# A change to a kernel

A Trainium2 kernel in raw Bass. Each change is traced through the code before it is run; then its result is given, and at the end why.

## The inputs

From the reference program:

~~~python
kernel_name = 'mk_hybrid_d1_jaxref_r8_a1f707'
~~~

The reference program's inputs, by name, type and shape:

~~~text
L0_attn_a_x: float32 [8, 512, 128]
L0_attn_a_Wq: float32 [128, 128]
L0_attn_a_Wk: float32 [128, 128]
L0_attn_a_Wv: float32 [128, 128]
L0_attn_a_g_scale: float32 []
L0_attn_b_Wq: float32 [128, 1024]
L0_attn_b_Wk: float32 [128, 1024]
L0_attn_b_Wv: float32 [128, 1024]
L0_attn_b_Wo: float32 [1024, 128]
L0_attn_b_rel_bias_table: float32 [32, 16]
L0_ffn_w_router: float32 [128, 8]
L0_ffn_w1: float32 [8, 128, 512]
L0_ffn_b1: float32 [8, 512]
L0_ffn_w2: float32 [8, 512, 128]
L0_ffn_b2: float32 [8, 128]
~~~

## The kernel

This version passes the check below. Parts that the changes do not touch are left out, as marked.

~~~python
import math
from contextlib import ExitStack
import numpy as np
import concourse.bass as bass
from concourse import mybir
F32 = mybir.dt.float32
F32R = mybir.dt.float32r
BF16 = mybir.dt.bfloat16
I32 = mybir.dt.int32
ALU = mybir.AluOpType
ACT = mybir.ActivationFunctionType
AX = mybir.AxisListType
P = 128
B, S, D = 8, 512, 128
TB = S // P
NT = B * TB
N_TOK = B * S
HEADS = 16
DA = D // HEADS
# ... lines 20 to 22 left out
GROUPS = HEADS // 4
HID = 512
HC = HID // P
E_N, TOPK = 8, 2
CAP = int(1.5 * 4 * 256 * TOPK / E_N)
CT = CAP // P
N_SLOT = E_N * CAP
ROW = D + 2
# ... lines 31 to 33 left out
BUCKETS = 32
REL = 1024
WREL = S + (TB - 1) * P
COPIES = 16
# ... lines 38 to 40 left out
    def __init__(self, sem, per, primed=True):
        self.sem, self.per, self.base = sem, per, self.BASE if primed else 0
# ... lines 43 to 46 left out
def prime(eng):
    while Signal.made:
        eng.sem_inc(Signal.made.pop().sem, Signal.BASE)
def wait(eng, signal, b, k):
    eng.wait_ge(signal.sem, signal.at(b, k))
class Chain:
    def __init__(self, eng, sem):
        self.eng, self.sem, self.n = eng, sem, 0
# ... lines 55 to 57 left out
    def hold(self):
        self.eng.wait_ge(self.sem, self.n)
# ... lines 60 to 64 left out
        self.step = Signal(sem(f"ln_step_{tag}"), 2 * TB)
# ... lines 66 to 69 left out
    return dict(stats=sb(f"ln_stats_{tag}", [P, TB, 6]), moments=sb(f"ln_moments_{tag}", [P, TB, 2]),
                var=sb(f"ln_vareps_{tag}", [P, TB]), rstd=sb(f"ln_r_{tag}", [P, TB]))
# ... lines 72 to 75 left out
class Router:
# ... lines 77 to 84 left out
    def __init__(self, nc, g, sb, sem, f, x, held, xT, bufs=1):
# ... lines 86 to 92 left out
        self.rows = [own(f"rows{n}", [P, TOPK, TB, ROW]) for n in range(bufs)]
        self.xT = xT
# ... lines 95 to 99 left out
        self.before = own("before", [P, TB + 1, E_N])
# ... lines 101 to 106 left out
        self.step = Signal(sem(f"r_step{f}"), self.SLOTS)
        self.pow_done = Signal(sem(f"r_pow{f}"), 1)
        self.turn_ps, self.logit_ps, self.count_ps = [Signal(sem(f"r_{n}{f}"), 1) for n in ("turn", "logits", "counts")]
        self.ex_ready = Signal(sem(f"r_ex{f}"), 1)
        self.copied = Signal(sem(f"r_copied{f}"), 1)
        self.scattered = Signal(sem(f"r_scattered{f}"), 16 * TOPK * TB, primed=False)
# ... lines 113 to 133 left out
    def norm_moments(self, dve, b):
        V = self.nc.vector
        wait(dve, self.step, b, self.STATS)
        dve.sem_inc(self.g["passed"], 1)
# ... lines 138 to 149 left out
    def copy_turned(self, dve, b, turned):
        wait(dve, self.turn_ps, b, 1)
        self.nc.vector.tensor_copy(self.xT[:, :], turned).then_inc(self.step.sem, 1)
# ... lines 153 to 158 left out
    def pick(self, dve, b, k):
        V, step = self.nc.vector, self.step
        values, at = ((self.ex, self.FIRST), (self.ex2, self.SECOND))[k]
        if k == 0:
            wait(dve, self.ex_ready, b, 1)
        V.tensor_reduce(self.m[:, k, :], values[:, :, :], AX.X, ALU.max).then_inc(step.sem, 1)
        wait(dve, step, b, at)
        V.tensor_tensor(self.eq[:, :, :], values[:, :, :], self.per_tile(self.m[:, k, :]), ALU.is_equal).then_inc(step.sem, 1)
        wait(dve, step, b, at + 1)
        V.tensor_tensor(self.rank[:, :, :], self.eq[:, :, :], self.per_expert(self.rev[:, :]), ALU.mult).then_inc(step.sem, 1)
        wait(dve, step, b, at + 2)
        V.tensor_reduce(self.wm[:, :], self.rank[:, :, :], AX.X, ALU.max).then_inc(step.sem, 1)
        wait(dve, step, b, at + 3)
        V.tensor_tensor(self.oh[:, k, :, :], self.per_expert(self.rev[:, :]), self.per_tile(self.wm[:, :]),
                        ALU.is_equal).then_inc(step.sem, 1)
        wait(dve, step, b, at + 4)
        if k == 0:
            V.scalar_tensor_tensor(out=self.ex2[:, :, :], in0=self.oh[:, 0, :, :], scalar=-2.0, in1=self.ex[:, :, :],
                                   op0=ALU.mult, op1=ALU.add).then_inc(step.sem, 1)
            wait(dve, step, b, at + 5)
    def run_counts(self, dve, b):
        V, step = self.nc.vector, self.step
# ... lines 181 to 185 left out
    def select(self, dve, b):
        for k in range(TOPK):
            self.pick(dve, b, k)
        self.run_counts(dve, b)
    def weigh(self, dve, b):
        V, step = self.nc.vector, self.step
# ... lines 192 to 195 left out
        V.tensor_tensor(self.rows[b % self.bufs][:, :, :, D], self.m[:, :, :], self.rtot[:, :].unsqueeze(1).to_broadcast([P, TOPK, TB]),
                        ALU.mult).then_inc(step.sem, 1)
        V.tensor_copy(self.rows[b % self.bufs][:, :, :, D + 1].bitcast(I32),
                      self.token_no[:, bass.ds(b * TB, TB), 0].unsqueeze(1).to_broadcast([P, TOPK, TB])).then_inc(step.sem, 1)
    def take_counts(self, dve, b, counts):
        V, step = self.nc.vector, self.step
        wait(dve, self.count_ps, b, 1)
        V.tensor_scalar(self.over[:, :, :], counts, float(CAP), float(2 * N_SLOT), ALU.is_ge, ALU.mult).then_inc(step.sem, 1)
        V.tensor_tensor(self.place[:, :, :], counts, self.per_expert(self.base[:, :]), ALU.add).then_inc(step.sem, 1)
    def address(self, dve, b):
        V, step = self.nc.vector, self.step
# ... lines 207 to 209 left out
        V.tensor_tensor(self.prod[:, :, :, :], self.oh[:, :, :, :],
                        self.place[:, :, :].unsqueeze(1).to_broadcast([P, TOPK, TB, E_N]), ALU.mult).then_inc(step.sem, 1)
# ... lines 212 to 215 left out
    def locate(self, dve, b, counts):
        self.weigh(dve, b)
        self.take_counts(dve, b, counts)
        self.address(dve, b)
    def turn(self, pe, b, turned, free):
        wait(pe, self.step, b, self.ROWS)
        free()
        for i in range(TB):
            last = self.nc.tensor.transpose(turned[:, i * P:(i + 1) * P], self.rows[b % self.bufs][:, 0, i, 0:D], self.g["ident"][:, :])
        last.then_inc(self.turn_ps.sem, 1)
    def logits(self, pe, b, out, free):
# ... lines 227 to 229 left out
        for i in range(TB):
            last = self.nc.tensor.matmul(out[:, i * E_N:(i + 1) * E_N], self.xT[:, i * P:(i + 1) * P], self.w[:, :],
                                         start=True, stop=True)
        last.then_inc(self.logit_ps.sem, 1)
    def counts(self, pe, b, out, free):
# ... lines 235 to 240 left out
    def exps(self, act, b):
        wait(act, self.step, b, self.SHIFTED)
        self.nc.scalar.activation(self.ex[:, :, :], self.shifted[:, :, :], ACT.Exp).then_inc(self.ex_ready.sem, 1)
# ... lines 244 to 247 left out
    def copy_rows(self, pool, b):
        wait(pool, self.step, b, self.ROWS)
        pool.sem_inc(self.g["passed_pool"], 1)
        self.nc.gpsimd.tensor_copy(self.rows[b % self.bufs][:, 1, :, 0:D], self.rows[b % self.bufs][:, 0, :, 0:D]).then_inc(self.copied.sem, 1)
    def scatter(self, pool, b, pieces=range(TOPK * TB)):
        wait(pool, self.copied, b, 1)
        wait(pool, self.step, b, self.SLOTS)
        pool.sem_inc(self.g["passed_pool"], 1)
        for piece in pieces:
            k, t = piece // TB, piece % TB
            self.nc.gpsimd.indirect_dma_start(
                self.g["slots"][self.f], bass.IndirectOffsetOnAxis(ap=self.slot[b % self.bufs][:, k, t:t + 1], axis=0),
                self.rows[b % self.bufs][:, k, t, :], None, bounds_check=N_SLOT - 1, oob_is_err=False).then_inc(self.scattered.sem, 16)
# ... lines 261 to 294 stand in the diff
        inv_sum = sb("inv_sum", [P, TB, 4])
        o_norm = sb("o_norm", [P, TB, 4, DA])
        zeros = sb("zeros", [P, TB * D])
        gs = sb("gs", [P, 1])
        gneg = sb("gneg", [P, 1])
        gbound = sb("gbound", [P, 1])
        score_ps = [ps(f"score_ps{n}", 2 * S) for n in range(2)]
        aux_ps = ps("aux_ps", 2 * S)
        o_ps = ps("o_ps", S)
        t_ps = ps("t_ps", S)
        w_in, w_ps, w_ready = sem("wa_in"), sem("wa_ps"), sem("wa_ready")
# ... lines 306 to 312 stand in the diff
        xT_ps = Signal(sem("xT_ps_a"), 1)
        xT_ready = Signal(sem("xT_ready_a"), 1)
        qk_ps = Signal(sem("qk_ps"), 1)
        v_ps = Signal(sem("v_ps"), 1)
        sq_ready = Signal(sem("sq_ready"), 1)
        v_staged = Signal(sem("v_staged"), 1)
        v_ready = Signal(sem("v_ready"), GROUPS)
# ... lines 320 to 325 left out
        stacks_in = [Signal(sem(f"stacks_in{i}"), 16 * 2) for i in range(GROUPS)]
        NCH = 32
        AT_PE, SQUARE_AT = [3, 5, 7, 17], 9
        ROUTE_MORE = dict(turn=23, logits=25, exps=28, counts=31)
        ROUTE_LAST = dict(turn=13, logits=15, exps=18, counts=25)
        s_ready = Signal(sem("s_ready"), NCH)
        p_ready = Signal(sem("p_ready"), NCH)
# ... lines 333 to 338 left out
        def store_rows(sp, b):
            wait(sp, res_done, b, GROUPS)
            sp.sem_inc(g["passed_sp"], 1)
            sp.dma_start(g["x_mid"].rearrange("(b t p) d -> b p t d", b=B, p=P)[bass.ds(b, 1), :, :, :].rearrange("o p t d -> (o p) t d"),
                         x_res[:, bass.ds(b * TB, TB), :]).then_inc(x_stored, 16)
        @block.sync
        def _(sp):
            x_all = g["x"].rearrange("b (t p) d -> p (b t) d", p=P)
            sp.dma_start(x_res[:, 0:TB, :], x_all[:, 0:TB, :]).then_inc(x_first, 16)
            for n, name in enumerate(("a_Wq", "a_Wk", "a_Wv")):
                sp.dma_start(w_raw[:, n, :], g[name]).then_inc(w_in, 16)
            sp.dma_start(gs[:, :], g["g_scale"].to_broadcast([P, 1])).then_inc(gs_in, 16)
            prime(sp)
            sp.dma_start(table[:, :], g["rel_table"]).then_inc(table_in, 16)
            sp.dma_start(onehot[:, :], g["onehot"]).then_inc(table_in, 16)
            sp.dma_start(x_res[:, TB:NT, :], x_all[:, TB:NT, :]).then_inc(x_rest, 16)
            sp.dma_start(g["e_b1"][:, :, :], g["b1"].rearrange("e (c p) -> p e c", p=P),
                         allow_slow_non_contiguous=True).then_inc(e_in, 16)
            sp.dma_start(g["e_b2"][:, :, :], g["b2"].rearrange("e d -> (e d)").unsqueeze(0).to_broadcast([P, E_N * D])
                         .rearrange("p (e d) -> p e d", d=D)).then_inc(e_in, 16)
            def parts_to_dram(b):
                for own, ready in enumerate((hi_ready, rest_ready)):
                    wait(sp, ready, b, 1)
                    sp.sem_inc(g["passed_sp"], 1)
                    for other in range(2):
                        sp.dma_start(q_dram[:, other, own].rearrange("h d t -> h d t"), parts[:, own, 0, :].bitcast(F32)).then_inc(parts_out.sem, 16)
                        if b >= 1:
                            sp.dma_start(k_dram[:, own, other].rearrange("h d t -> h d t"), parts[:, own, 1, :].bitcast(F32)).then_inc(parts_out.sem, 16)
                wait(sp, parts_out, b, 16 * 8)
                sp.sem_inc(g["passed_sp"], 1)
            def stacks(b):
                if b >= 2:
                    wait(sp, s_ready, b - 2, NCH)
                    sp.sem_inc(g["passed_sp"], 1)
                for grp in range(GROUPS):
                    for stack, dram in ((k_stack, k_dram), (q_stack, q_dram)):
                        sp.dma_start(stack[b % 2][:, grp, :].bitcast(F32),
                                     dram[4 * grp:4 * grp + 4].rearrange("h m n d t -> (h m n d) t")).then_inc(stacks_in[grp].sem, 16)
            def spread_bias():
# ... lines 378 to 390 stand in the diff
                    sp.sem_inc(g["passed_sp"], 1)
                if before:
                    store_rows(sp, b - 1)
                if b == 0:
                    spread_bias()
# ... lines 396 to 402 left out
            for n in range(B):
                blank(0, n, slots_clear)
            clear_y()
            batch(1, True)
            for n in range(B):
                blank(1, n, cleared)
# ... lines 409 to 411 left out
        @block.gpsimd
        def _(pool):
# ... lines 414 to 424 left out
            ch.link(nc.gpsimd.memset(blank_rows[:, :, :], 0.0))
            nc.gpsimd.iota(blank_rows[:, :, ROW - 1:ROW].bitcast(I32), pattern=[[0, CT], [0, 1]],
# ... lines 427 to 430 left out
            nc.gpsimd.memset(v_ext[:, :, :, DA:DA + 1], 1.0).then_inc(clear_a, 1)
            pool.wait_ge(clear_a, 2)
            def move_v(grp):
                heads = slice(4 * grp, 4 * grp + 4)
                nc.gpsimd.tensor_copy(v_ext[:, :, heads, 0:DA], v_stage[:, :, heads, :]).then_inc(v_ready.sem, 1)
# ... lines 436 to 439 left out
            def batch(b, before):
# ... lines 441 to 443 left out
                for grp in range(GROUPS):
                    wait(pool, av_done, b, 2 * grp + 2)
                    pool.sem_inc(g["passed_pool"], 1)
# ... lines 447 to 456 left out
            for grp in range(GROUPS):
                move_v(grp)
            inverse_std(TB, NT, 2)
# ... lines 460 to 463 left out
            def scatter_after(b, groups_done, part):
                wait(pool, av_done, B - 1, groups_done)
                pool.sem_inc(g["passed_pool"], 1)
# ... lines 467 to 484 left out
        def _(act):
            act.wait_ge(w_ps, 1)
            nc.scalar.activation(w3[:, :], t_ps[:, 0:3 * D], ACT.Copy).then_inc(w_ready, 1)
            act.wait_ge(gs_step, 2)
            def square(b):
                wait(act, qk_ps, b, 1)
                nc.scalar.activation(squares[:, :], aux_ps[:, :], ACT.Square).then_inc(sq_ready.sem, 1)
            def attend(b, before, more):
                at = ROUTE_MORE if more else ROUTE_LAST
                for c in range(NCH):
                    q = c // 4
                    wait(act, s_ready, b, c + 1)
# ... lines 497 to 502 left out
                    nc.scalar.activation(probs[q % 2][:, c % 4 // 2, pair:pair + 2, :].rearrange("p h t -> p (h t)"), score_ps[c % 2][:, :], ACT.Exp,
                                         bias=gbound[:, :]).then_inc(p_ready.sem, 1)
# ... lines 505 to 508 left out
            def bias_table():
                act.wait_ge(table_ps, 1)
                for q in range(2):
                    nc.scalar.activation(bias_rows[:, q * S:(q + 1) * S], score_ps[1][0:HEADS, q * S:(q + 1) * S],
                                         ACT.Copy, scale=-1.0).then_inc(table_sb, 1)
            def first_k_parts():
                for own, ready in enumerate((hi_ready, rest_ready)):
                    wait(act, ready, 0, 1)
                    act.sem_inc(g["passed_act"], 1)
                    for other in range(2):
                        act.dma_start(k_dram[:, own, other].rearrange("h d t -> h d t"), parts[:, own, 1, :].bitcast(F32)).then_inc(parts_out.sem, 16)
# ... lines 520 to 528 left out
        def _(dve):
# ... lines 530 to 534 left out
            def prepare(b, stage):
# ... lines 536 to 543 left out
                elif stage == 1:
                    wait(dve, xT_ps, b, 1)
                    nc.vector.tensor_copy(xT[:, :], aux_ps[:, 0:S]).then_inc(xT_ready.sem, 1)
                elif stage == 2:
                    wait(dve, v_ps, b, 1)
                    wait(dve, v_ready, 0, b * GROUPS)
                    nc.vector.tensor_copy(v_stage[:, :, :, :],
                                          (t_ps[:, :] if b == 0 else aux_ps[:, S:2 * S]).rearrange("p (t h d) -> p t h d", t=TB, h=HEADS)).then_inc(v_staged.sem, 1)
# ... lines 552 to 577 left out
                else:
                    wait(dve, qkT_ps, b, 1)
                    wait(dve, parts_out, 0, b * parts_out.per)
                    nc.vector.tensor_copy(parts[:, 0, :, :].rearrange("p n t -> p (n t)"), aux_ps[:, :]).then_inc(hi_ready.sem, 1)
# ... lines 582 to 585 left out
            def statistics(lo, hi, n):
                for t in range(lo, hi):
                    nc.vector.bn_stats(stats[:, t, :], x_res[:, t, :]).then_inc(ln_step, 1)
# ... lines 589 to 593 left out
            def take(b, grp):
                wait(dve, av_done, b, 2 * grp + 2)
                nc.vector.tensor_copy(o_sb[:, :], o_ps[:, :]).then_inc(o_copied.sem, 1)
            def finish(b, grp):
                wait(dve, oT_ps, b, grp + 1)
                o_t = t_ps[:, :].rearrange("p (t h w) -> p t h w", t=TB, h=4)
                nc.vector.reciprocal(inv_sum[:, :, :], o_t[:, :, :, DA]).then_inc(on_step.sem, 1)
# ... lines 601 to 609 left out
            counts = aux_ps[:, S + TB * E_N:S + 2 * TB * E_N].rearrange("p (t e) -> p t e", e=E_N)
            def batch(b, before):
# ... lines 612 to 615 left out
                if before:
                    finish(b - 1, 3)
                    wait(dve, res_done, b - 1, GROUPS)
# ... lines 619 to 639 left out
            def last_batch(b):
                take(b - 1, 3)
                finish(b - 1, 3)
                wait(dve, res_done, b - 1, GROUPS)
# ... lines 644 to 672 left out
            wait(dve, res_done, B - 1, GROUPS)
# ... lines 674 to 681 left out
        def _(pe):
# ... lines 683 to 688 left out
            def prepare(b, stage):
# ... lines 690 to 713 left out
                else:
                    wait(pe, unit_ready, b, 1)
                    for n in range(2):
                        for i in range(TB):
                            last = nc.tensor.transpose(aux_ps[:, n * S + i * P:n * S + (i + 1) * P],
                                                       qk_unit[:, i, n * D:(n + 1) * D], g["ident"][:, :])
                    last.then_inc(qkT_ps.sem, 1)
            def scores(b, c, before):
# ... lines 722 to 727 left out
                elif c == 1:
                    pe.wait_ge(table_sb, 2)
                for n in range(2):
                    r = 32 * (2 * (c % 2) + n)
                    last = nc.tensor.matmul(score_ps[c % 2][:, n * S:(n + 1) * S],
                                            k_stack[b % 2][r:r + 32, grp, kt * P:(kt + 1) * P],
                                            q_stack[b % 2][r:r + 32, grp, :], start=True, stop=True)
                last.then_inc(s_ready.sem, 1)
# ... lines 736 to 750 left out
            def to_tokens(b, grp):
# ... lines 752 to 754 left out
                else:
                    wait(pe, on_step, 0, b * 2 * GROUPS)
# ... lines 757 to 761 left out
            counts = aux_ps[:, S + TB * E_N:S + 2 * TB * E_N]
            def attend(b, before, more):
                at = ROUTE_MORE if more else ROUTE_LAST
                for q in range(8):
                    if before and q == 1:
                        to_tokens(b - 1, GROUPS - 1)
                    if q >= 3 and q % 2 == 1:
                        to_tokens(b, (q - 3) // 2)
                    for part in range(4):
# ... lines 771 to 783 left out
                        if before and c == at["counts"]:
                            r.counts(pe, b - 1, counts, lambda: None)
            def bias_table():
                pe.wait_ge(table_in, 32)
                for q in range(2):
                    last = nc.tensor.matmul(score_ps[1][0:HEADS, q * S:(q + 1) * S], table[:, :],
                                            onehot[:, q * S:(q + 1) * S], start=True, stop=True)
# ... lines 791 to 793 left out
            bias_table()
            prepare(0, 3)
            attend(0, False, True)
            for b in range(1, B - 1):
                attend(b, True, True)
            attend(B - 1, True, False)
            for n in range(2):
                values(B - 1, 7, n)
            to_tokens(B - 1, GROUPS - 1)
# ... lines 803 to 820 stand in the diff
        def sb(name, shape, dt=F32):
            return ctx.enter_context(nc.sbuf_tensor(f"{name}_f{f}", shape, dt))
        def ps(name, cols):
            return ctx.enter_context(nc.psum_tensor(f"{name}_f{f}", [P, cols], F32))
        two = range(2)
        w1, w2 = weights or (sb("w1", [D, E_N, HID]), sb("w2", [P, E_N, HC, D]))
        loaded = [sem(f"e_loaded{f}_{e}") for e in range(E_N)]
        rows = sb("rows", [P, E_N, CT, ROW])
        rT = [sb(f"rT{n}", [D, CAP]) for n in two]
        hT = [sb(f"hT{n}", [P, HC, CAP]) for n in two]
        o_b = [sb(f"o_b{n}", [P, CT, D]) for n in two]
        o_g = sb("o_g", [P, E_N, CT, D])
# ... lines 833 to 842 left out
        @block.sync
        def _(sp):
            if f == 1:
                before["bias_read"](sp)
            for e in range(E_N):
                sp.dma_start(w1[:, e, :], g["w1"][e]).then_inc(loaded[e], 16)
                sp.dma_start(w2[:, e, :, :], g["w2"][e].rearrange("(c p) d -> p c d", p=P)).then_inc(loaded[e], 16)
            before["rows"](sp)
# ... lines 851 to 864 stand in the diff
                pe.wait_ge(loaded[e], there)
                if e >= 1:
                    pe.wait_ge(rT_ready, e)
                for c in range(CT):
                    last = nc.tensor.transpose(T_ps[:, c * P:(c + 1) * P], rows[:, e, c, 0:D], g["ident"][:, :])
# ... lines 870 to 879 left out
            for e in range(E_N):
# ... lines 881 to 885 left out
                for c in range(CT):
# ... lines 887 to 892 left out
        @block.scalar
        def _(act):
            for e in range(E_N):
# ... lines 896 to 901 left out
                for m in range(HC):
                    act.wait_ge(h_ps, e * HC + m + 1)
                    nc.scalar.activation(hT[e % 2][:, m, :], H_ps[m][:, 0:CAP], ACT.Relu,
                                         bias=b1[:, e, m:m + 1]).then_inc(h_ready, 1)
        @block.vector
        def _(dve):
            for e in range(E_N):
# ... lines 909 to 911 left out
                nc.vector.tensor_tensor(o_b[e % 2][:, :, :], O_ps[e % 2][:, 0:CT * D].rearrange("p (c d) -> p c d", d=D),
                                        b2[:, e, :].unsqueeze(1).to_broadcast([P, CT, D]), ALU.add).then_inc(ob_ready, 1)
                dve.wait_ge(loaded[e], there)
                dve.wait_ge(ob_ready, e + 1)
                nc.vector.tensor_tensor(o_g[:, e, :, :], o_b[e % 2][:, :, :],
                                        rows[:, e, :, D:D + 1].to_broadcast([P, CT, D]), ALU.mult).then_inc(og_ready, 1)
        @block.gpsimd
        def _(pool):
            for e in range(E_N):
                pool.wait_ge(og_ready, e + 1)
                if e >= ways:
                    pool.wait_ge(sent[e % ways], 16 * CT * (e // ways))
                for c in range(CT):
                    nc.gpsimd.indirect_dma_start(targets[e % ways], bass.IndirectOffsetOnAxis(ap=rows[:, e, c, ROW - 1:ROW].bitcast(I32), axis=0),
                                                 o_g[:, e, c, :], None, bounds_check=N_TOK - 1, oob_is_err=False,
                                                 compute_op=ALU.add).then_inc(sent[e % ways], 16)
            for n in range(ways):
                pool.wait_ge(sent[n], 16 * CT * E_N // ways)
        return sent
def attention_b(nc, g, sem, block, sent):
    ctx = ExitStack()
    with ctx:
        def sb(name, shape, dt=F32):
            return ctx.enter_context(nc.sbuf_tensor(name, shape, dt))
        def ps(name, cols):
            return ctx.enter_context(nc.psum_tensor(name, [P, cols], F32))
# ... lines 938 to 944 left out
        xn = sb("xn_b", [P, TB, D])
        xT = sb("xT_b", [D, S])
        wq, wk, wv, wo, bias = (g["wb"][name] for name in ("wq", "wk", "wv", "wo", "bias"))
        v = sb("v_b", [P, TB, HEADS * DH])
# ... lines 949 to 953 left out
        low = [sb(f"low{n}", [P, 2, TB]) for n in two]
# ... lines 955 to 965 left out
        NS = PAIRS * TB
# ... lines 967 to 969 left out
        r = Router(nc, g, sb, sem, 1, x_ring, HELD, xn[:, :, :].rearrange("p t d -> p (t d)"))
# ... lines 971 to 973 left out
        s_ready = Signal(sem("s_ready_b"), NS)
# ... lines 975 to 990 left out
        ND = NS // 2
# ... lines 992 to 995 left out
        Y_AT = (3 + ND, 1)
# ... lines 997 to 999 left out
            n = d // 2 + 1
            return n if d % 2 == 0 and 0 <= n < PAIRS else None
        def laps(b, s, more):
            return [(b, s)] + ([(b + 1, s - ND)] if more else [])
        turned, logits, counts = r_ps[:, :], r_ps[:, 0:TB * E_N], r_ps[:, TB * E_N:2 * TB * E_N]
# ... lines 1005 to 1011 stand in the diff
            if not (isinstance(b, int) and b == 0 and k <= 0):
                wait(eng, signal, b, k)
        def own(s):
            return slice(s * DH, (s + 1) * DH)
        def await_crossing(eng, b, n, done):
            times = (b * PAIRS + n) // 2 + done
# ... lines 1018 to 1029 left out
        def store_out(sp, b):
            wait(sp, res_done, b, 1)
            sp.sem_inc(g["passed_sp"], 1)
            sp.dma_start(g["out"].rearrange("b (t p) d -> b p t d", p=P)[bass.ds(b, 1), :, :, :].rearrange("o p t d -> (o p) t d"),
                         x_tiles(b)).then_inc(x_out, 16)
        @block.sync
        def _(sp):
            prime(sp)
            x_mid, y_odd = (g[n].rearrange("(t p) d -> p t d", p=P) for n in ("x_mid", "y_odd"))
            def load_x(b):
                if b >= HELD:
                    wait(sp, r.step, b - HELD, r.ROWS)
                    sp.wait_ge(x_out, 16 * (b - HELD + 1))
                    sp.sem_inc(g["passed_sp"], 1)
                sp.dma_start(x_tiles(b), x_mid[:, b * TB:(b + 1) * TB, :]).then_inc(x_in[b % HELD], 16)
            def load_y(b):
                if b >= 1:
                    wait(sp, xT_ps, b - 1, 1)
                    sp.sem_inc(g["passed_sp"], 1)
                sp.dma_start(xn[:, :, :], y_odd[:, b * TB:(b + 1) * TB, :]).then_inc(y_in, 16)
            sp.wait_ge(sent[0], 16 * CT * E_N // 2)
            load_x(0)
            sp.wait_ge(sent[1], 16 * CT * E_N // 2)
# ... lines 1053 to 1056 left out
            def cross(b, n):
                wait(sp, blocked, b, WIDTH * (n + 1))
                since(sp, av_done, b, n - 1)
                sp.sem_inc(g["passed_sp"], 1)
# ... lines 1061 to 1063 left out
            def inverse_rows(b, n):
                wait(sp, inv_done, b, n + 1)
                sp.sem_inc(g["passed_sp"], 1)
# ... lines 1067 to 1072 left out
                sp.sem_inc(g["passed_sp"], 1)
                since(sp, ctx_ready, b, n - 1)
                sp.sem_inc(g["passed_sp"], 1)
                for s in two:
                    sp.dma_start(inv_row[n % 2][own(s), :],
                                 row[s].rearrange("t p -> (t p)").unsqueeze(0).to_broadcast([DH, S])).then_inc(inv_in[n % 2], 16)
# ... lines 1079 to 1096 left out
        def _(pool):
            for n in two:
                nc.gpsimd.memset(inv_pad[n][:, :], 0.0).then_inc(pad_clear, 1)
            def cross(b, n):
                wait(pool, blocked, b, WIDTH * (n + 1))
                since(pool, av_done, b, n - 1)
                pool.sem_inc(g["passed_pool"], 1)
# ... lines 1104 to 1139 left out
        def _(pe):
            pe.wait_ge(g["wb"]["loaded"], 16 * (4 + P // COPIES))
# ... lines 1142 to 1175 left out
            def scores(b, k):
# ... lines 1177 to 1183 left out
                last.then_inc(s_ready.sem, 1)
# ... lines 1185 to 1223 left out
            def extra(b, d, part, more):
# ... lines 1225 to 1233 left out
                elif pair_of(d) is not None:
                    project(b, pair_of(d), part)
            def step(b, s, more, routed=None):
                at = laps(b, s, more)
                for part in two:
                    for e, d in at:
                        if 0 <= d < ND:
                            scores(e, 2 * d + part)
                for part in two:
                    for e, d in at:
                        if 0 <= d - 1 < ND and part == 1:
# ... lines 1245 to 1247 left out
                    if routed is not None:
                        routing(routed, s + ND, part)
                for e, d in at:
                    if d % 2 == 0 and 0 <= d - 4 < ND:
# ... lines 1252 to 1257 left out
            def routing(b, d, part):
                if (d, part) == ROUTE["turn"]:
                    r.turn(pe, b, turned, lambda: wait(pe, qk_ready, b + 1, 10) if b + 1 < B else wait(pe, res_done, b, 1))
                elif (d, part) == ROUTE["logits"]:
                    r.logits(pe, b, logits, lambda: wait(pe, qk_ready, b + 1, 12) if b + 1 < B else None)
                elif (d, part) == ROUTE["counts"]:
                    r.counts(pe, b, counts, lambda: wait(pe, qk_ready, b + 1, 16) if b + 1 < B else None)
# ... lines 1265 to 1274 left out
        @block.scalar
        def _(act):
            def copy_xT(b):
                since(act, qk_ps, b, 0)
                wait(act, xT_ps, b, 1)
                nc.scalar.activation(xT[:, :], m_ps[:, :], ACT.Copy).then_inc(xT_ready.sem, 1)
# ... lines 1281 to 1286 left out
            def copy_qk(b, n, part):
                if part == 0:
                    since(act, s_ready, b, 4 * n - 4)
# ... lines 1290 to 1299 left out
            def exps(b, k, s):
                n, i = k // TB, k % TB
                if i == 0 and s == 0:
                    since(act, inv_ready, b, n - 1)
                wait(act, low_ready, b, 2 * k + s + 1)
                nc.scalar.activation(tile[(b * NS + k) % RING][s][:, :], tile[(b * NS + k) % RING][s][:, :], ACT.Exp,
                                     bias=low[n % 2][:, s, i:i + 1], scale=-1.0,
                                     accum_out=sums[n % 2][:, s, i:i + 1]).then_inc(p_ready.sem, 1)
            def extra(b, d, part):
                if (d, part) == X_AT:
                    copy_xT(b)
                elif v_at(b, d, part) is not None:
                    copy_v(b, v_at(b, d, part))
                elif pair_of(d) is not None:
# ... lines 1314 to 1319 stand in the diff
                            copy_pT(e, 2 * (d - 1) + part)
                    if part == 0:
                        for e, d in at:
                            if 0 <= d < ND:
                                exps(e, 2 * d, 0)
                    for e, d in at:
                        extra(e, d, part)
                    if part == 0:
                        continue
                    for e, d in at:
                        if 0 <= d < ND:
# ... lines 1331 to 1338 stand in the diff
                for d in range(FIRST, LAST):
                    step(b, d, True, b - 1)
            for d in range(FIRST, LAST):
                step(B - 1, d, False, B - 2)
            r.exps(act, B - 1)
        @block.vector
        def _(dve):
            def whole(b):
                dve.wait_ge(x_in[b % HELD], 16 * (b // HELD + 1))
                dve.wait_ge(y_in, 16 * (b + 1))
                nc.vector.tensor_tensor(x_tiles(b), x_tiles(b), xn[:, :, :], ALU.add).then_inc(x_whole.sem, 1)
# ... lines 1350 to 1353 left out
            def norm_moments(b):
                wait(dve, ln.step, b, TB)
                dve.sem_inc(g["passed"], 1)
# ... lines 1357 to 1360 left out
            def norm_rows(b):
# ... lines 1362 to 1365 left out
                for i in range(TB):
                    nc.vector.tensor_scalar(xn[:, i, :], x_tiles(b)[:, i, :], lnb["moments"][:, i, 0:1],
# ... lines 1368 to 1374 left out
            def lowest(b, k, s):
# ... lines 1376 to 1378 left out
                if s == 0:
                    wait(dve, s_ready, b, k + 1)
                dve.sem_inc(g["passed"], 1)
                nc.vector.tensor_tensor_reduce(out=tile[(b * NS + k) % RING][s][:, :], in0=s_ps[k % 2][s][:, :],
                                               in1=bias[:, h, off:off + S], scale=1.0, scalar=3.0e38,
                                               op0=ALU.add, op1=ALU.min,
                                               accum_out=low[n % 2][:, s, i:i + 1]).then_inc(low_ready.sem, 1)
            def block(b, k):
# ... lines 1387 to 1415 left out
            def routing(b, d):
                if d == ROUTE["stats"]:
                    wait(dve, res_done, b, 1)
                    r.norm_stats(dve, b)
                    r.norm_moments(dve, b)
                if d == ROUTE["rows"]:
                    r.norm_rows(dve, b)
                if d == ROUTE["copy"]:
                    wait(dve, xT_ps, min(b + 1, B - 1), 1)
# ... lines 1425 to 1433 stand in the diff
                if d == ROUTE["take"]:
                    r.take_counts(dve, b, tiles(counts))
                if d == ROUTE["address"]:
                    r.address(dve, b)
            def step(b, s, more, routed=None):
                at = laps(b, s, more)
                for e, d in at:
                    if 5 <= d < 5 + ND and d % 2 == 1:
                        finish(e, (d - 5) // 2)
                for part in two:
                    for e, d in at:
                        if 0 <= d < ND:
                            for s_ in two:
                                lowest(e, 2 * d + part, s_)
                    for e, d in at:
                        if 0 <= d - 1 < ND:
                            block(e, 2 * (d - 1) + part)
                    for e, d in at:
                        if part == 0 and 2 <= d < 2 + ND and d % 2 == 0:
# ... lines 1453 to 1463 left out
                if routed is not None:
                    routing(routed, s + ND)
# ... lines 1466 to 1470 left out
            dve.wait_ge(g["wb"]["loaded"], 16 * (4 + P // COPIES))
# ... lines 1472 to 1483 left out
        def bias_read(sp):
            wait(sp, low_ready, B - 1, 2 * NS)
            sp.sem_inc(g["passed_sp"], 1)
        def before_rows(sp):
            store_out(sp, B - 1)
# ... lines 1489 to 1495 stand in the diff
        def sem(name):
            return ctx.enter_context(nc.semaphore(name))
        def sb(name, shape, dt=F32):
            return ctx.enter_context(nc.sbuf_tensor(name, shape, dt))
        g["ident"] = sb("ident", [P, P])
        g["ones"] = sb("ones_sq", [P, P])
        g["upper"] = sb("upper", [P, P])
        g["neg_half"] = sb("neg_half", [P, NT])
# ... lines 1504 to 1508 left out
        g["passed_sp"] = sem("passed_sp")
        g["passed_pool"] = sem("passed_pool")
        g["passed_act"] = sem("passed_act")
        g["bias_skew"] = nc.dram_tensor("bias_skew", (HEADS, COPIES + 1, REL), F32, kind="Internal").ap()
        g["q_parts"] = nc.dram_tensor("q_parts", (HEADS, 2, 2, DA, S), F32, kind="Internal").ap()
        g["k_parts"] = nc.dram_tensor("k_parts", (HEADS, 2, 2, DA, S), F32, kind="Internal").ap()
        g["inv_rows"] = nc.dram_tensor("inv_rows", (PAIRS, 2, TB, P), F32, kind="Internal").ap()
        g["slots"] = [nc.dram_tensor(f"slots{f}", (N_SLOT, ROW), F32, kind="Internal").ap() for f in range(2)]
        g["x_mid"] = nc.dram_tensor("x_mid", (N_TOK, D), F32, kind="Internal").ap()
        g["y_odd"] = nc.dram_tensor("y_odd", (N_TOK, D), F32, kind="Internal").ap()
        block = ctx.enter_context(nc.Block())
        with ExitStack() as late:
            def hold(name, shape, side="right"):
                return late.enter_context(nc.sbuf_tensor(name, shape, F32, side=side))
            g["wb"] = dict(wq=hold("wq", [D, HEADS * DH]), wk=hold("wk", [D, HEADS * DH]), wv=hold("wv", [D, HEADS * DH]),
                           wo=hold("wo", [P, PAIRS, D]), loaded=sem("wb_in"))
# ... lines 1525 to 1537 stand in the diff
        experts(nc, g, sem, block, 1, [g["out"].rearrange("b s d -> (b s) d")], None, before)
def bucket_onehot():
    rel = np.arange(-(S - 1), REL - (S - 1))
    n, exact = BUCKETS // 2, BUCKETS // 4
    dist = np.abs(rel)
    far = np.log(np.maximum(dist, 1).astype(np.float32) / np.float32(exact)) / np.float32(math.log(128 / exact)) * np.float32(n - exact)
    far = np.where(dist < exact, 0, far).astype(np.int32) + exact
    bucket = (rel > 0) * n + np.where(dist < exact, dist, np.minimum(far, n - 1))
    return (np.arange(BUCKETS)[:, None] == bucket[None, :]).astype(np.float32)
# ... lines 1547 to 1550 left out
def kernel(**inputs):
# ... lines 1552 to 1562 left out
    arrays["in_onehot"] = bucket_onehot()
    g["onehot"] = nc.dram_tensor("in_onehot", (BUCKETS, REL), F32, kind="ExternalInput").ap()
# ... lines 1565 to 1568 left out
~~~

## The check

Each version is built for the chip and then run in the instruction-level simulator with its race detector on. The run must end, and the outputs must be finite and agree with the reference within bounds. A version can fail by a data race, a semaphore race, a deadlock, NaN or inf, wrong values, a read of memory that it has not written, or a refusal by the build. The simulator fills memory that was never written with NaN and refuses most reads of bytes that still belong to an earlier tile. The race detector takes semaphore waits and drains, with what follows from them, as order. Queue order serves between TensorE's matmuls and transposes, except in the row-tile case below; on another engine it does not order a compute instruction's write after an earlier compute instruction's read, whatever the distance. It also counts as data races, when nothing orders them, two engines on one PSUM bank and 32-partition quadrant, reads included; two matmuls from different row tiles of one tiling mode into one bank and quadrant; and two Pool instructions in which different Q7 cores both read or both write the same 16 partitions, the cores being counted from each operand's start partition. A wait on an engine's compute instruction covers its earlier compute instructions. Most reads of SBUF or PSUM bytes last written under another tensor's name are refused, padding included.

## Change 1, to the kernel above

~~~diff
--- before.py
+++ after.py
@@ -261,34 +261,38 @@
     def landed(self, pool, b):
         wait(pool, self.scattered, b, 16 * TOPK * TB)
         pool.sem_inc(self.rows_free.sem, 1)
-def attention_a(nc, g, sem, block):
+def attention_a(nc, g, sem, block, bias):
     ctx = ExitStack()
     with ctx:
         def sb(name, shape, dt=F32):
             return ctx.enter_context(nc.sbuf_tensor(name, shape, dt))
         def ps(name, cols):
             return ctx.enter_context(nc.psum_tensor(name, [P, cols], F32))
-        x_res = g["x_res"]
+        xn = sb("xn_a", [P, TB, D])
+        xT = sb("xT_a", [D, S])
+        w_raw = sb("w_raw", [P, 3, P])
+        w3 = sb("w3", [P, 3 * D])
+        squares = sb("squares", [P, TB * 2 * D])
+        qk_unit = sb("qk_unit", [P, TB, 2 * D])
+        parts = sb("parts", [P, 2, 2, S], F32R)
+        q_stack = [sb(f"q_stack{n}", [P, GROUPS, S], F32R) for n in range(2)]
+        k_stack = [sb(f"k_stack{n}", [P, GROUPS, S], F32R) for n in range(2)]
+        v_stage = sb("v_stage", [P, TB, HEADS, DA])
+        x_res = sb("x_res", [P, NT, D])
+        blank_rows = sb("blank_rows", [P, CT, ROW])
+        bias_rows = sb("bias_rows", [HEADS, REL])
+        onehot = sb("bucket_onehot", [BUCKETS, REL])
+        table = sb("bias_table", [BUCKETS, HEADS])
         r = Router(nc, g, sb, sem, 0, x_res, B, sb("xT_r0", [D, S]), bufs=2)
         stats, moments = sb("ln_stats_a", [P, NT, 6]), sb("ln_moments_a", [P, NT, 2])
         var, rstd = sb("ln_vareps_a", [P, NT]), sb("ln_r_a", [P, NT])
         ln_step, ln_var, ln_rstd = sem("ln_step_a"), sem("ln_var_a"), sem("ln_rstd_a")
         xn_ready = Signal(sem("xn_ready_a"), TB)
-        xn = sb("xn_a", [P, TB, D])
-        xT = sb("xT_a", [D, S])
-        w_raw = sb("w_raw", [P, 3, P])
-        w3 = sb("w3", [P, 3 * D])
-        squares = sb("squares", [P, TB * 2 * D])
         norms = sb("norms", [P, TB * 2 * HEADS])
         norms_c = sb("norms_c", [P, TB * 2 * HEADS])
         inv_norms = sb("inv_norms", [P, TB * 2 * HEADS])
         newton = sb("newton", [P, TB * 2 * HEADS])
         newton2 = sb("newton2", [P, TB * 2 * HEADS])
-        qk_unit = sb("qk_unit", [P, TB, 2 * D])
-        parts = sb("parts", [P, 2, 2, S], F32R)
-        q_stack = [sb(f"q_stack{n}", [P, GROUPS, S], F32R) for n in range(2)]
-        k_stack = [sb(f"k_stack{n}", [P, GROUPS, S], F32R) for n in range(2)]
-        v_stage = sb("v_stage", [P, TB, HEADS, DA])
         v_ext = sb("v_ext", [P, TB, HEADS, VW])
         probs = [sb(f"probs_a{n}", [P, 2, 4, S]) for n in range(2)]
         o_sb = sb("o_sb", [P, S])
@@ -306,7 +310,6 @@
         x_first, x_rest, e_in, const_step = sem("x_first"), sem("x_rest"), sem("e_in"), sem("const_step")
         zero_ready = sem("zero_ready")
         table_in, table_ps, table_sb = sem("table_in"), sem("table_ps"), sem("table_sb")
-        blank_rows, bias_rows, onehot, table = g["blank"], g["rows"], g["onehot_sb"], g["table_sb"]
         cleared, slots_clear, x_stored = sem("cleared"), sem("slots_clear"), sem("x_stored")
         gs_in, gs_step = sem("gs_in"), sem("gs_step")
         clear_a = sem("clear_a")
@@ -378,13 +381,13 @@
                 sp.wait_ge(table_sb, 2)
                 sp.sem_inc(g["passed_sp"], 1)
                 sp.dma_start(g["bias_skew"][:, 0:COPIES, :],
-                             g["rows"][:, :].unsqueeze(1).to_broadcast([HEADS, COPIES, REL])).then_inc(cleared, 16)
+                             bias_rows[:, :].unsqueeze(1).to_broadcast([HEADS, COPIES, REL])).then_inc(cleared, 16)
             def clear_y():
                 for n in range(B):
                     sp.dma_start(g["y_odd"].rearrange("(b p r) d -> b p (r d)", b=B, p=P)[n], zeros[:, :]).then_inc(cleared, 16)
             def blank(f, n, done):
                 sp.dma_start(g["slots"][f][bass.ds(n * CAP, CAP), :].rearrange("(p r) w -> p (r w)", p=P),
-                             g["blank"][:, :, :].rearrange("p r w -> p (r w)")).then_inc(done, 16)
+                             blank_rows[:, :, :].rearrange("p r w -> p (r w)")).then_inc(done, 16)
             def batch(b, before):
                 for grp in range(GROUPS):
                     wait(sp, stacks_in[grp], b, 16 * 2)
@@ -803,18 +806,30 @@
             r.turn(pe, B - 1, turned, lambda: None)
             r.logits(pe, B - 1, logits, lambda: None)
             r.counts(pe, B - 1, counts, lambda: None)
+        flat = g["bias_skew"].rearrange("h c r -> h (c r)")
+        step = P // COPIES
+        def load_bias(sp, parts):
+            for n in parts:
+                low = P - 1 - n
+                part = flat[:, low:low + COPIES * (REL - step)].rearrange("h (p r) -> p h r", r=REL - step)[:, :, 0:WREL]
+                sp.dma_start(bias[n:P:step, :, :], part).then_inc(g["wb"]["loaded"], 16)
         def before_rows(sp):
             wb = g["wb"]
             for name in ("wv", "wq", "wk"):
                 sp.dma_start(wb[name][:, :], g["b_W" + name[1]]).then_inc(wb["loaded"], 16)
             sp.dma_start(wb["wo"][:, :, :], g["b_Wo"].rearrange("(n p) d -> p n d", p=P)).then_inc(wb["loaded"], 16)
+            sp.wait_ge(cleared, 16 * (1 + 2 * B))
+            wait(sp, s_ready, B - 1, NCH)
+            sp.sem_inc(g["passed_sp"], 1)
+            load_bias(sp, range(0, step - 2))
             store_rows(sp, B - 1)
-            sp.wait_ge(cleared, 16 * (1 + 2 * B))
             sp.wait_ge(x_stored, 16 * B)
             sp.wait_ge(e_in, 32)
             wait(sp, r.scattered, B - 1, r.scattered.per)
             sp.sem_inc(g["passed_sp"], 1)
-        return before_rows
+        def rest(sp):
+            load_bias(sp, range(step - 2, step))
+        return dict(rows=before_rows, rest=rest)
 def experts(nc, g, sem, block, f, targets, weights, before):
     ctx = ExitStack()
     with ctx:
@@ -851,14 +866,7 @@
             src = g["slots"][f].rearrange("(e c p) w -> e p c w", e=E_N, p=P)
             for e in range(E_N):
                 sp.dma_start(rows[:, e, :, :], src[e]).then_inc(loaded[e], 16)
-            if f == 0:
-                wb = g["wb"]
-                flat = g["bias_skew"].rearrange("h c r -> h (c r)")
-                step = P // COPIES
-                for n in range(step):
-                    low = P - 1 - n
-                    part = flat[:, low:low + COPIES * (REL - step)].rearrange("h (p r) -> p h r", r=REL - step)[:, :, 0:WREL]
-                    sp.dma_start(wb["bias"][n:P:step, :, :], part).then_inc(wb["loaded"], 16)
+            before["rest"](sp)
         @block.tensor
         def _(pe):
             def turn(e):
@@ -1005,7 +1013,7 @@
         def tiles(t):
             return t.rearrange("p (t e) -> p t e", e=E_N)
         ROUTE = dict(stats=20, rows=22, turn=(23, 1), copy=23, logits=(25, 1), shift=25,
-                     exps=26, pick=27, runs=28, counts=(29, 1), take=29, address=30)
+                     exps=26, first=26, second=28, runs=28, counts=(29, 1), take=29, address=30)
         R_STEPS = range(20, 31)
         PIECES = [range(2 * n, 2 * n + 2) for n in range(4)]
         def since(eng, signal, b, k):
@@ -1314,6 +1322,8 @@
                     copy_qk(b, pair_of(d), part)
             def step(b, s, more, routed=None):
                 at = laps(b, s, more)
+                if routed is not None and s + ND == ROUTE["exps"]:
+                    r.exps(act, routed)
                 for part in two:
                     for e, d in at:
                         if 0 <= d - 1 < ND and part == 1:
@@ -1331,8 +1341,6 @@
                             exps(e, 2 * d, 1)
                             exps(e, 2 * d + 1, 0)
                             exps(e, 2 * d + 1, 1)
-                if routed is not None and s + ND == ROUTE["exps"]:
-                    r.exps(act, routed)
             for d in range(LEAD, LAST):
                 step(0, d, d >= FIRST)
             for b in range(1, B - 1):
@@ -1425,9 +1433,10 @@
                     r.copy_turned(dve, b, turned)
                 if d == ROUTE["shift"]:
                     r.shift(dve, b, tiles(logits))
-                if d == ROUTE["pick"]:
-                    for k in range(TOPK):
-                        r.pick(dve, b, k)
+                if d == ROUTE["first"]:
+                    r.pick(dve, b, 0)
+                if d == ROUTE["second"]:
+                    r.pick(dve, b, 1)
                 if d == ROUTE["runs"]:
                     r.run_counts(dve, b)
                     r.weigh(dve, b)
@@ -1489,7 +1498,9 @@
             sp.wait_ge(x_out, 16 * B)
             wait(sp, r.scattered, B - 1, r.scattered.per)
             sp.sem_inc(g["passed_sp"], 1)
-        return dict(bias_read=bias_read, rows=before_rows)
+        def rest(sp):
+            pass
+        return dict(bias_read=bias_read, rows=before_rows, rest=rest)
 def build(nc, g):
     ctx = ExitStack()
     with ctx:
@@ -1525,13 +1536,9 @@
             with ExitStack() as first:
                 weights = [first.enter_context(nc.sbuf_tensor(name, shape, F32, side="right"))
                            for name, shape in (("w1_f0", [D, E_N, HID]), ("w2_f0", [P, E_N, HC, D]))]
-                with ExitStack() as early:
-                    g["x_res"] = early.enter_context(nc.sbuf_tensor("x_res", [P, NT, D], F32))
-                    g["blank"] = early.enter_context(nc.sbuf_tensor("blank_rows", [P, CT, ROW], F32))
-                    g["rows"] = early.enter_context(nc.sbuf_tensor("bias_rows", [HEADS, REL], F32))
-                    g["onehot_sb"] = early.enter_context(nc.sbuf_tensor("bucket_onehot", [BUCKETS, REL], F32))
-                    g["table_sb"] = early.enter_context(nc.sbuf_tensor("bias_table", [BUCKETS, HEADS], F32))
-                    before = dict(rows=attention_a(nc, g, sem, block))
+                with ExitStack() as later:
+                    bias = later.enter_context(nc.sbuf_tensor("bias_ahead", [P, HEADS, WREL], F32))
+                before = attention_a(nc, g, sem, block, bias)
                 g["wb"]["bias"] = hold("bias", [P, HEADS, WREL], "left")
                 sent = experts(nc, g, sem, block, 0, [g["x_mid"], g["y_odd"]], weights, before)
             before = attention_b(nc, g, sem, block, sent)
~~~

### Trace

1. The hunks, in order.
- 261: `attention_a` takes `bias`. `x_res`, `blank_rows`, `bias_rows`, `bucket_onehot` and `bias_table` become local; the left-side allocation order changes, with `xn_a` to `v_stage` first.
- 306: the `g[...]` aliases are removed.
- 378: `spread_bias` and `blank` use the local names.
- 803: new `load_bias`. `before_rows` issues parts 0 to 5 into `bias` after waits on `cleared` and `s_ready`; `rest` issues parts 6 and 7. All increment `wb["loaded"]`.
- 851: the bias load of `experts` 0 is replaced by `before["rest"](sp)`.
- 1005: ROUTE of `attention_b`: `pick=27` becomes `first=26`, `second=28`.
- 1314, 1331: `r.exps` moves from the end of ACT's step to its start.
- 1425: the two picks are split.
- 1489: an empty `rest` for `experts` 1.
- 1525: `bias_ahead` is allocated and freed at once, passed to `attention_a`; `hold("bias", ..., "left")` stays.

2. Shapes. TB = 4, WREL = 512 + 384 = 896, `step` = 128 / 16 = 8, GROUPS = 4, CAP = 384, CT = 3, ROW = 130. `bias_ahead` and `bias` are each 16 × 896 × 4 = 57344 bytes per partition.

3. Address of `bias_ahead`. It is taken without `side`, and freed when `later` closes. `attention_a` then allocates from that point and frees all on return; `hold("bias", "left")` comes next. If the default side is the left, both tensors cover the same bytes, offsets 0 to 57343. The ordering of hunk 261 fits that: `xn_a` 0 to 2047, `xT_a` to 4095, `w_raw` to 5631, `w3` to 7167, `squares` to 11263, `qk_unit` to 15359, `parts` (8192) to 23551, `q_stack` (2 × 8192) to 39935, `k_stack` to 56319, `v_stage` 56320 to 58367. The range ends 1024 bytes inside `v_stage`; `x_res` starts at 58368, outside it.

4. Space. The tensors of `attention_a` are the same set as before in another order. `bias_ahead` is never alive together with them in the allocator, and is as large as `bias`, which takes the same place with the same right-side tensors alive. No peak grows.

5. The DMA pattern. For n = 0, `low` = 127, slice end 127 + 16 × 1016 = 16383; for n = 7, `low` = 120. `flat` has 17 × 1024 = 17408 columns per head, and only copies 0 to 15 (below 16384) are touched. `bias[n:P:step]` names 16 partitions, each once over the eight parts. The source was written by `spread_bias`; `sp.wait_ge(cleared, 16 * (1 + 2 * B))` = 272 counts 1 + 8 + 8 DMAs, all of them, and now stands before the first load.

6. The count on `wb["loaded"]`. Four weight DMAs, six parts, two parts: 12 × 16 = 192, equal to `16 * (4 + P // COPIES)`. The wait is for the full total, so no partial count meets it.

7. Do the six early loads overwrite bytes still in use? They follow `wait(sp, s_ready, B - 1, NCH)`, the last scores matmul of batch 7.
- `q_stack`, `k_stack`: last read by those matmuls; the wait covers them.
- `xT_a`, `w3`, `qk_unit`: read by earlier PE instructions, covered by the same wait.
- `parts`: read by DMAs that SP awaits with `wait(sp, parts_out, b, 16 * 8)` before the stacks load.
- `xn_a`, `squares`, `w_raw`: their accesses feed the chain `prepare` → `unit_ready` → transposes → `parts` → stacks of batch 7.
- `v_stage`: Pool's `move_v` for batch 7. Offset 1024 covers tiles 0 and 1 for all heads, so every group's copy reads overlapped bytes. Whether the last scores matmul follows `v_ready` for group 3 depends on `values` (lines 736 to 750) and Pool's lines 447 to 456, which are left out. A race here is possible and cannot be shown from the printed lines.

8. `before["bias_read"](sp)` for `experts` 1 and the removed block. The removed loop held no waits. Parts 6 and 7 are issued at the old place, behind all of `before_rows`. `experts` 0 allocates after `hold("bias")`, so its `rows` lie above offset 57343.

9. Who writes the bytes that `attention_b` reads as `bias`? It takes `bias` from `g["wb"]["bias"]`, the tensor named "bias", and reads it in `lowest`: `in1=bias[:, h, off:off + S]`. Before the change the removed DMA wrote `wb["bias"][n:P:step, :, :]`, under that name. Now `load_bias` writes `bias[n:P:step, :, :]`, where `bias` is the parameter of `attention_a`, bound to `bias_ahead`. `rest` is a closure over the same parameter, so parts 6 and 7 go to `bias_ahead` too. `g["wb"]["bias"]` is only assigned after `attention_a` returns, and no printed line writes it any more. The first `lowest(0, 0, 0)` reads all 128 partitions of "bias", bytes last written under "bias_ahead". The check refuses most reads of bytes last written under another tensor's name. If the two addresses differed, the read would meet never-written bytes or leftovers of `attention_a`, the same class of failure. DVE's `wait_ge(g["wb"]["loaded"], 192)` orders the read after the loads but does not change the name.

10. Use of the handle after its context closed. `bias_ahead` is sliced after `later` has exited. The passing code's `before_rows` already slices `x_res` after `early` closed, inside `experts`, which shows that the builder accepts a freed handle as a DMA operand (there as source). A refusal at build is unlikely.

11. Routing in `attention_b`, ACT. `r.exps` at the start of step 26 waits for `SHIFTED`, raised by DVE at the end of its step 25. DVE's step 25 needs the logits of PE at (25, 1), and PE's step 25 needs ACT work of steps up to 25 by the printed structure; `r.logits` waits on `qk_ready` (b + 1, 12), whose place against ACT's step 26 rests on `pair_of` and constants that are left out. With `pair_of(d)` = d // 2 + 1 on even d only, the logits at odd 25 wait for copies of an earlier even step. `ex` is rewritten only after `SHIFTED` of the next batch, far behind both picks.

12. Routing, DVE. `pick(b, 0)` at the end of step 26 waits on `ex_ready`, now raised at the start of ACT's step 26, so no cycle forms. The order of increments on `step` stays pick 0, pick 1, `run_counts`, `weigh`: at d = 28 `second` is written before `runs`. `pick(b, 1)` reads `ex2`, behind `wait(dve, step, b, at + 5)`. Steps 26 and 28 lie in `R_STEPS`. All this is reached only after batch 0's `lowest`.

13. Weighing. Two candidates stand. The overwrite of `v_stage` (step 7) would come earlier in the run, but it is only possible and hangs on unseen lines; PE's values for the late groups plausibly tie it to `v_ready`. The read of "bias" over bytes written as "bias_ahead" (step 9) follows from printed lines on every schedule, at the first `tensor_tensor_reduce` of `attention_b`. The forecast is a refused read of another tensor's bytes.

Verdict before the run: it reads memory that it has not written, or goes out of bounds (chance of passing: 10 in 100).

### Result

The version read memory that it had not written, or went out of bounds.

~~~text
RuntimeError: Attempt to read data for sbuf tensor bias (id: 86) accessed memory that's potentially conflicting with
  - bias_ahead (line 1540, 
~~~

## Trying a fix

Step 9 found this fault. The message's "sbuf tensor bias (id: 86)" is the tensor that `lowest` reads; `bias_ahead`, with line 1540, is what all eight `load_bias` parts wrote. The message is cut there. `load_bias` runs once `g["wb"]["bias"]` exists, so it can write that tensor.

~~~diff
--- before.py
+++ after.py
@@ -813,5 +813,5 @@
                 low = P - 1 - n
                 part = flat[:, low:low + COPIES * (REL - step)].rearrange("h (p r) -> p h r", r=REL - step)[:, :, 0:WREL]
-                sp.dma_start(bias[n:P:step, :, :], part).then_inc(g["wb"]["loaded"], 16)
+                sp.dma_start(g["wb"]["bias"][n:P:step, :, :], part).then_inc(g["wb"]["loaded"], 16)
         def before_rows(sp):
             wb = g["wb"]
~~~

Writer and reader now share the name "bias", at the address it held before, and both calls of `load_bias` come from `experts`, after the `hold`. The count of 192 and the space stay. The early parts overlap `v_stage`, whose last Pool reads are ordered if left-out waits on `v_ready` precede the last scores matmul. That is likely, so passing is favoured. Chance of passing: 80 in 100.

The patched version passed the check.

The run confirms that the eight `load_bias` parts may write `g["wb"]["bias"]` directly; the patched version was not run on a chip. Writer and reader share one tensor, and no wait or early load is given up. If the two tensors have one address, which is likely, the patched program moves the same bytes to the same place in the same order, so the patch only quiets the check. The forecast's `v_stage` order guessed at left-out waits; no race was reported, and no run tested the routing hunks alone. The stand-in `bias_ahead` and the parameter `bias` are now unused and could go.

## Why change 1 failed

The rule that decides the case comes from the check: most reads of SBUF or PSUM bytes last written under another tensor's name are refused. Before the change the loop in `experts` protected these lines, since it wrote `wb["bias"][n:P:step, :, :]`, the handle that `attention_b` takes.

With both tensors of 57344 bytes at one address and the wait on `g["wb"]["loaded"]` for 192, a chip would likely read the right values; only the checker objects (not run).

The trace in hindsight. Step 9 decided it. Step 3 rested on a guess, that the default side is the left; the message confirms an overlap of the two tensors, not the offsets. Step 10's doubt is settled: the failing version was built with its writes through a freed handle, and the patched version writes through a held one. Step 7's race on `v_stage` rested on left-out lines; the patched version keeps those early loads and that wait on `s_ready`, and no race was reported. Steps 11 and 12 leaned on left-out constants; the patched version has the same routing and ends.

To carry over. When a load is moved earlier into a stand-in tensor meant to alias a later allocation, follow the handle that the DMA writes and the handle that the reader takes, and check that they are the same tensor, not only the same bytes.
